# A change to a kernel

A Trainium2 kernel in Tile for eight cores. Each change is traced through the code before it is run; then its result is given, and at the end why.

## The inputs

From the reference program:

~~~python
kernel_name = 'mk_macaron_d2_jaxref_r8_66591e'
~~~

The reference program's inputs, by name, type and shape, before any split over the cores:

~~~text
L0_attn_x: bfloat16 [2, 1024, 128]
L0_attn_Wq: bfloat16 [1024, 128]
L0_attn_Wk: bfloat16 [1024, 128]
L0_attn_Wv: bfloat16 [1024, 128]
L0_attn_Wo: bfloat16 [128, 1024]
L0_ffn_weight: bfloat16 [128, 128]
L0_ffn_bias: bfloat16 [128]
L0_ffn_delta_w: bfloat16 [128, 4]
L0_ffn_delta_act: bfloat16 [1]
L1_attn_W_qkv: bfloat16 [128, 384]
L1_attn_b_qkv: bfloat16 [384]
L1_attn_W_proj: bfloat16 [128, 128]
L1_attn_b_proj: bfloat16 [128]
L1_ffn_gate_w: bfloat16 [16, 128]
L1_ffn_Wg: bfloat16 [16, 512, 128]
L1_ffn_Wu: bfloat16 [16, 512, 128]
L1_ffn_Wd: bfloat16 [16, 128, 512]
L1_ffn_Sg: bfloat16 [256, 128]
L1_ffn_Su: bfloat16 [256, 128]
L1_ffn_Sd: bfloat16 [128, 256]
~~~

## The kernel

This version passes the check below. Parts that the changes do not touch are left out, as marked.

~~~python
import math
import ml_dtypes
import numpy as np
import concourse.bass as bass
from concourse import mybir
ALU = mybir.AluOpType
ACT = mybir.ActivationFunctionType
AX = mybir.AxisListType
F32 = mybir.dt.float32
BF16 = mybir.dt.bfloat16
F16 = mybir.dt.float16
F32R = mybir.dt.float32r
I32 = mybir.dt.int32
LN2 = math.log(2.0)
CORES = [list(range(8))]
SHIFTS = [25, 20, 15, 10, 5]
def input_shard_spec():
    c8 = ("core_a", "core_b", "hbm")
    return {
        "L0_attn_x": (None, c8, None),
        "L0_attn_Wq": (c8, None),
        "L0_attn_Wk": (c8, None),
        "L0_attn_Wv": (c8, None),
        "L0_attn_Wo": (None, c8),
        "L1_ffn_Wg": (c8, None, None),
        "L1_ffn_Wu": (c8, None, None),
        "L1_ffn_Wd": (c8, None, None),
    }
def _bf(a):
    return np.asarray(a, np.float32).astype(ml_dtypes.bfloat16)
def _split3(v):
    v = np.asarray(v, np.float64)
    out = []
    for _ in range(3):
        p = np.asarray(v).astype(np.float16).astype(np.float64)
        out.append(p)
        v = v - p
    return out
BF_COLS = {}
F_COLS = {}
def _pack(parts, cols):
    off = 0
    mats = []
    for name, m in parts:
        full = np.zeros((128, m.shape[1]), np.float64)
        full[: m.shape[0]] = m
        cols[name] = (off, m.shape[0], m.shape[1])
        off += m.shape[1]
        mats.append(full)
    return np.concatenate(mats, 1)
def _tables():
    k = np.arange(128)
    ident = np.eye(128)
    tri = (k[None, :] >= k[:, None]).astype(float)
    strict = (k[:, None] < k[None, :]).astype(float)
    n = np.arange(64)
    grp, ex = n // 32, n % 2
    til = (n % 4) // 2 * 8 + (n % 32) // 4
# ... lines 59 to 62 left out
    )
    thr = np.arange(128)
    thrmask = (np.arange(64)[None] == (thr // 64 * 32 + (thr % 64) // 2)[:, None]).astype(float)
    blk1 = (thr[:, None] // 64 == np.arange(2)[None]).astype(float)
    blk2 = ((thr[:, None] // 32 == np.arange(4)[None]) & (thr[:, None] % 32 < 8)).astype(float)
    tri65 = np.concatenate([prefix.astype(float), np.ones((1, 64))], 0)
    iota = np.tile(np.arange(256)[None], (128, 1))
    bf = _pack(
        [
            ("ident", ident),
            ("tri", tri),
            ("strict", strict),
            ("negi", -1024.0 * ident),
            ("ones", np.ones((128, 128))),
            ("iota", iota),
            ("tri65", tri65),
            ("thrmask", thrmask),
            ("thrmaskh", -0.5 * thrmask),
            ("blk1", blk1),
            ("blk2", blk2),
        ],
        BF_COLS,
    )
    e_of, thr_of, ch_of = k // 64, (k % 64) // 2, k % 2
    rows = np.arange(32)
    sel = np.concatenate(
        [
            ((rows[:, None] // 2 == 8 * ch_of[None] + j) & (rows[:, None] % 2 == e_of[None])).astype(float)
            for j in range(8)
        ],
        1,
    )
    own_e = np.concatenate([np.arange(64)[None] // 32 == e_of[:, None]], 1).astype(float)
    pick = np.stack([(k == 0), (k == 64)], 1).astype(float)
    ccol = np.stack([(k % 64) + 64 * j for j in range(4)], 1)
    f = _pack(
        [
            ("identf", ident),
            ("nhalf", np.full((128, 2), -0.5)),
            ("one16", np.ones((128, 32))),
            ("sel", sel),
            ("lastown", (thr_of[:, None] + 1) * 2.0**-23),
            ("lastrow", own_e * (np.arange(64)[None] % 32 + 1) * 2.0**-23),
            ("onesf", np.ones((128, 128))),
            ("pick", pick),
# ... lines 108 to 110 left out
    )
    own = np.stack([thr_of << sh for sh in SHIFTS], 1)
    row = np.stack([(own_e * (np.arange(64)[None] % 32)).astype(np.int64) << sh for sh in SHIFTS], 1)
    ints = np.concatenate([own, row.reshape(128, -1)], 1).astype(np.int32)
    return bf, f, ints
def _alibi():
    slopes = np.array([2.0 ** (-0.5 * (h + 1)) for h in range(16)])
    t = np.arange(1024)
    qc = np.zeros((8, 128, 1024))
    kc = np.zeros((8, 128, 1024))
    eh = np.zeros((8, 128, 2, 128))
    i = np.arange(128)
    dmin = np.minimum(i[:, None] - i[None, :], 0)
    for c in range(8):
        for g in range(4):
# ... lines 126 to 128 left out
            for r, p in enumerate(_split3(sl * t)):
                kc[c, base + r] = p
                qc[c, base + r] = 1.0
            for r, p in enumerate(_split3(-sl * t)):
                qc[c, base + 3 + r] = p
                kc[c, base + 3 + r] = 1.0
        for h in range(2):
            eh[c, :, h] = np.exp(slopes[2 * c + h] * dmin)
    return np.concatenate([qc, kc, eh.reshape(8, 128, 256)], 2).astype(np.float16)
class Kern:
    def __init__(self, tc, ins, outs):
        self.tc, self.nc, self.ins, self.outs = tc, tc.nc, ins, outs
    def bf(self, name):
        o, r, w = BF_COLS[name]
        return self.cbf[0:r, o : o + w]
    def f(self, name):
        o, r, w = F_COLS[name]
        return self.cf[0:r, o : o + w]
    def gather(self, dst, src):
        with self.tc.collective(replica_groups=CORES, shared_outs=[dst[:]], sems=1) as cc:
            (recv,) = cc.sems
            cc.remote_dma_broadcast_einops(dst[:], src[:], remote_sem=recv, repeat="R p f -> S p R f")
            cc.wait_inc(recv, 16, acquire=[dst[:]])
    def alltoall(self, dst, src):
        with self.tc.collective(replica_groups=CORES, shared_outs=[dst[:]], sems=1) as cc:
            (recv,) = cc.sems
            cc.remote_dma_broadcast_einops(dst[:], src[:], remote_sem=recv, rearrange="R p S f -> S p R f")
            cc.wait_inc(recv, 16, acquire=[dst[:]])
    def setup(self):
        nc, C, ins = self.nc, self.C, self.ins
        self.x = self.W.tile([128, 2, 128], F32, name="x0", tag="x0", bufs=1)
        self.xin = C.tile([128, 2, 128], BF16, name="xin")
        nc.sync.dma_start(out=self.xin[:], in_=ins["L0_attn_x"][:, :, :].rearrange("t p d -> p t d"))
        small = C.tile([128, 8], BF16, name="small")
        self.small = small
        nc.scalar.dma_start(out=small[:, 0:4], in_=ins["L0_ffn_delta_w"][:, :])
        nc.scalar.dma_start(out=small[:, 4:5], in_=ins["L0_ffn_delta_act"][None, :].to_broadcast([128, 1]))
        self.wq0 = C.tile([128, 128], BF16, name="wq0")
        nc.sync.dma_start(out=self.wq0[:], in_=ins["L0_ffn_weight"][:, :])
        self.cf = C.tile([128, self.tb_f.shape[1]], F32, name="cf")
        self.cbf = C.tile([128, self.tb_bf.shape[1]], BF16, name="cbf")
        nc.sync.dma_start(out=self.cf[:, 0:162], in_=self.tb_f[:, 0:162])
        nc.sync.dma_start(out=self.cbf[:], in_=self.tb_bf[:, :])
        self.bias0 = C.tile([1, 128], BF16, name="bias0")
        nc.scalar.dma_start(out=self.bias0[:], in_=ins["L0_ffn_bias"][None, :])
        nc.vector.tensor_copy(out=self.x[:], in_=self.xin[:])
        self.id16 = C.tile([128, 128], F16, name="id16")
        nc.vector.tensor_copy(out=self.id16[:], in_=self.bf("ident"))
        self.rawa = C.tile([128, 4, 128], BF16, name="rawa")
        for i, w in enumerate(("Wq", "Wk", "Wv", "Wo")):
            nc.sync.dma_start(out=self.rawa[:, i, :], in_=ins["L0_attn_" + w][:, :])
    def setup_late(self):
        nc, C, ins = self.nc, self.C, self.ins
        raw = self.W.tile([128, 16, 2, 256], BF16, name="rawm", tag="sel", bufs=1)
        raw = raw[:].rearrange("p a b c -> p (a b c)")[:, 0:3072]
        raw = raw.rearrange("p (e i t d) -> p e i t d", e=2, i=3, t=4)
        for e in range(2):
            for i, w in enumerate(("Wg", "Wu")):
                nc.sync.dma_start(out=raw[:, e, i], in_=ins["L1_ffn_" + w][e].rearrange("(t p) d -> p t d", p=128))
            nc.sync.dma_start(out=raw[:, e, 2], in_=ins["L1_ffn_Wd"][e].rearrange("d (t i) -> d t i", i=128))
        raws = C.tile([128, 3, 2, 128], BF16, name="raws")
        for i, w in enumerate(("Sg", "Su")):
            nc.sync.dma_start(out=raws[:, i], in_=ins["L1_ffn_" + w].rearrange("(t p) d -> p t d", p=128))
        nc.sync.dma_start(out=raws[:, 2], in_=ins["L1_ffn_Sd"].rearrange("d (t i) -> d t i", i=128))
        rawg = C.tile([16, 128], BF16, name="rawg")
        nc.sync.dma_start(out=rawg[:], in_=ins["L1_ffn_gate_w"][:, :])
        self.raw, self.raws, self.rawg = raw, raws, rawg
        nf = self.tb_f.shape[1]
        nc.sync.dma_start(out=self.cf[:, 162:nf], in_=self.tb_f[:, 162:nf])
        self.ints = C.tile([128, self.tb_i.shape[1]], I32, name="ints")
        nc.sync.dma_start(out=self.ints[:], in_=self.tb_i[:, :])
        pid = nc.sync.partition_id()
        self.al = C.tile([128, 2304], F16, name="al")
        nc.sync.dma_start(out=self.al[:], in_=self.tb_al[bass.ds(pid * 128, 128), :])
        wqkv = ins["L1_attn_W_qkv"]
        bqkv = ins["L1_attn_b_qkv"]
        self.wpad = C.tile([128, 2, 2, 32], BF16, name="wpad")
        nc.gpsimd.memset(self.wpad[:], 0.0)
        self.bcol = C.tile([128, 2], BF16, name="bcol")
        nc.gpsimd.memset(self.bcol[:], 0.0)
        for i in range(2):
            for h in range(2):
                nc.sync.dma_start(out=self.wpad[:, i, h, 0:8], in_=wqkv[:, bass.ds(pid * 16 + (128 * i + 8 * h), 8)])
            for g in range(4):
                nc.sync.dma_start(
                    out=self.bcol[32 * g : 32 * g + 8, i : i + 1],
                    in_=bqkv[bass.ds(pid * 16 + (128 * i + 8 * (g % 2)), 8)][:, None],
                )
        self.wv2 = C.tile([128, 16], BF16, name="wv2")
        nc.sync.dma_start(out=self.wv2[:], in_=wqkv[:, bass.ds(pid * 16 + 256, 16)])
        self.bv2 = C.tile([128, 16], BF16, name="bv2")
        nc.sync.dma_start(out=self.bv2[:], in_=bqkv[bass.ds(pid * 16 + 256, 16)][None, :].to_broadcast([128, 16]))
        self.wproj = C.tile([128, 128], BF16, name="wproj")
        nc.sync.dma_start(out=self.wproj[:], in_=ins["L1_attn_W_proj"][:, :])
        self.bproj = C.tile([1, 128], BF16, name="bproj")
        nc.sync.dma_start(out=self.bproj[:], in_=ins["L1_attn_b_proj"][None, :])
    def prep_moe_weights(self):
        nc, C = self.nc, self.C
        ident = self.bf("ident")
        self.wT = C.tile([128, 2, 3, 512], BF16, name="wT")
        for e in range(2):
            for i in range(3):
                ps = self.P.tile([128, 4, 128], BF16, name="pst", tag="t")
                for t in range(4):
                    nc.tensor.transpose(ps[:, t, :], self.raw[:, e, i, t, :], ident)
                nc.vector.tensor_copy(out=self.wT[:, e, i, :], in_=ps[:].rearrange("p a b -> p (a b)"))
        self.sT = C.tile([128, 3, 2, 128], BF16, name="sT")
        for i in range(3):
            ps = self.P.tile([128, 2, 128], BF16, name="pst2", tag="t")
            for t in range(2):
                nc.tensor.transpose(ps[:, t, :], self.raws[:, i, t, :], ident)
            nc.vector.tensor_copy(out=self.sT[:, i], in_=ps[:])
        self.gT = C.tile([128, 16], BF16, name="gT")
        ps = self.P.tile([128, 16], BF16, name="pst3", tag="t")
        nc.tensor.transpose(ps[:], self.rawg[:], ident[0:16, 0:16])
        nc.vector.tensor_copy(out=self.gT[:], in_=ps[:])
    def layernorm(self, x, out):
        nc, W = self.nc, self.W
        nt = x.shape[1]
        st = W.tile([128, nt, 6], F32, name="st", tag=f"st{nt}", bufs=2)
        mv = W.tile([128, nt, 2], F32, name="mv", tag=f"mv{nt}", bufs=2)
        for t in range(nt):
            nc.vector.bn_stats(out=st[:, t, :], in_=x[:, t, :])
            nc.vector.bn_aggr(out=mv[:, t, :], in_=st[:, t, :])
        rs = W.tile([128, 2, nt], F32, name="rs", tag=f"rs{nt}", bufs=2)
        nc.vector.tensor_scalar(out=rs[:, 0, :], in0=mv[:, :, 1], scalar1=1e-5, scalar2=None, op0=ALU.add)
        nc.gpsimd.tensor_tensor(out=rs[:, 1, :], in0=rs[:, 0, :], in1=self.f("nhalf")[:, 0:nt], op=ALU.pow)
        for t in range(nt):
            nc.vector.tensor_scalar(
                out=out[:, t, :], in0=x[:, t, :], scalar1=mv[:, t, 0:1], scalar2=rs[:, 1, t : t + 1],
                op0=ALU.subtract, op1=ALU.mult,
            )
    def transpose_split(self, xn, dst, t):
        nc = self.nc
        ps = self.P.tile([128, 128], F32, name="psts", tag="t")
        nc.tensor.transpose(ps[:], xn, self.f("identf"))
        nc.scalar.copy(out=dst[:, 0, t, :], in_=ps[:])
        nc.vector.tensor_tensor(out=dst[:, 1, t, :], in0=ps[:], in1=dst[:, 0, t, :], op=ALU.subtract)
    def quant(self, x, nb, out, inv_mul, scale_mul, tag):
        nc, W = self.nc, self.W
        def t(shape, dt, n):
            return W.tile(shape, dt, name=tag + n, tag="q" + n + str(nb), bufs=2)
# ... lines 271 to 278 left out
        nc.vector.reciprocal(out=inv[:], in_=p2[:])
        def mul(o, a, m):
            if isinstance(m, float) or m.shape[1] == 1:
                nc.vector.tensor_scalar(out=o, in0=a, scalar1=m, scalar2=None, op0=ALU.mult)
            else:
                nc.vector.tensor_tensor(out=o, in0=a, in1=m, op=ALU.mult)
        mul(inv[:], inv[:], inv_mul)
        sc = t([128, nb], F32, "sc")
        mul(sc[:], p2[:], scale_mul)
        xs = t([128, nb, 32], F32, "xs")
        nc.vector.tensor_tensor(out=xs[:], in0=x, in1=inv[:].unsqueeze(2).to_broadcast([128, nb, 32]), op=ALU.mult)
        nc.vector.tensor_scalar(out=xs[:], in0=xs[:], scalar1=6.0, scalar2=-6.0, op0=ALU.min, op1=ALU.max)
        ab = t([128, nb, 32], F32, "ab")
        nc.vector.tensor_scalar(
            out=ab[:].bitcast(I32), in0=xs[:].bitcast(I32), scalar1=0x7F800000, scalar2=None, op0=ALU.bitwise_and
        )
        nc.vector.tensor_scalar(out=ab[:], in0=ab[:], scalar1=1.0, scalar2=6291456.0, op0=ALU.max, op1=ALU.mult)
        big = t([128, nb, 32], F32, "big")
        nc.vector.tensor_tensor(out=big[:], in0=xs[:], in1=ab[:], op=ALU.add)
        nc.vector.tensor_tensor(out=xs[:], in0=big[:], in1=ab[:], op=ALU.subtract)
        nc.vector.tensor_tensor(out=out, in0=xs[:], in1=sc[:].unsqueeze(2).to_broadcast([128, nb, 32]), op=ALU.mult)
    def prep_qffn(self):
        nc, C = self.nc, self.C
        th = C.tile([128, 5], F32, name="th")
        nc.scalar.activation(out=th[:], in_=self.small[:, 0:5], func=ACT.Tanh, scale=4.0)
        dp = C.tile([128, 5], F32, name="dp")
        nc.scalar.activation(out=dp[:], in_=th[:], func=ACT.Exp, scale=0.5 * LN2)
        dm = C.tile([128, 5], F32, name="dm")
# ... lines 307 to 309 left out
        ws = C.tile([128, 5], F32, name="ws")
# ... lines 311 to 313 left out
        wf = C.tile([128, 4, 32], F32, name="wf")
        nc.vector.tensor_copy(out=wf[:].rearrange("p a b -> p (a b)"), in_=self.wq0[:])
        wq = C.tile([128, 4, 32], F32, name="wqq")
        self.quant(wf[:], 4, wq[:], dm[:, 0:4], ws[:, 0:4], "w")
        ps = self.P.tile([128, 128], F32, name="pswq", tag="t")
        nc.tensor.transpose(ps[:], wq[:].rearrange("p a b -> p (a b)"), self.f("identf"))
        self.wqT = C.tile([128, 2, 128], BF16, name="wqT")
        nc.vector.tensor_copy(out=self.wqT[:, 0, :], in_=ps[:])
        nc.vector.tensor_tensor(out=self.wqT[:, 1, :], in0=ps[:], in1=self.wqT[:, 0, :], op=ALU.subtract)
        self.hbias = C.tile([1, 128], BF16, name="hbias")
        nc.vector.tensor_scalar(out=self.hbias[:], in0=self.bias0[:], scalar1=0.5, scalar2=None, op0=ALU.mult)
    def qffn(self, x, out):
        nc, W = self.nc, self.W
        nt = x.shape[1]
        nb = 4 * nt
        xn = W.tile([128, nt, 128], F32, name="xnq", tag=f"xnq{nt}", bufs=2)
        self.layernorm(x, xn)
        y = W.tile([128, nt, 128], BF16, name="yq", tag=f"yq{nt}", bufs=2)
        self.quant(
            xn[:].rearrange("p t (b i) -> p (t b) i", i=32), nb, y[:].rearrange("p t (b i) -> p (t b) i", i=32),
            self.ainv, 0.25, "a",
        )
        ps = self.P.tile([128, nt, 128], BF16, name="pstr", tag="t")
        for t in range(nt):
            nc.tensor.transpose(ps[:, t, :], y[:, t, :], self.bf("ident"))
        yT = W.tile([128, nt, 128], BF16, name="yT", tag=f"yT{nt}", bufs=2)
        nc.scalar.copy(out=yT[:], in_=ps[:])
        ps = self.P.tile([128, nt, 128], F32, name="psf", tag="t")
        for t in range(nt):
            for i in range(2):
                nc.tensor.matmul(ps[:, t, :], yT[:, t, :], self.wqT[:, i, :], start=(i == 0), stop=False)
            nc.tensor.matmul(ps[:, t, :], self.bf("ones")[0:1, :], self.hbias[:], start=False, stop=True)
        nc.vector.tensor_tensor(out=out, in0=ps[:], in1=x, op=ALU.add)
    def prep_attn1(self):
        nc, C = self.nc, self.C
        ps = self.P.tile([128, 3, 128], BF16, name="psw", tag="t")
        for i in range(3):
            nc.tensor.transpose(ps[:, i, :], self.rawa[:, i, :], self.bf("ident"))
        self.waT = C.tile([128, 3, 128], BF16, name="waT")
        nc.vector.tensor_copy(out=self.waT[:], in_=ps[:])
        self.wo = C.tile([65, 2, 129], BF16, name="wo")
        nc.gpsimd.memset(self.wo[:], 0.0)
        nc.gpsimd.memset(self.wo[64:65, :, 128:129], 1.0)
        ps = self.P.tile([64, 2, 128], BF16, name="pswo", tag="t")
        for h in range(2):
            nc.tensor.transpose(ps[:, h, :], self.rawa[:, 3, 64 * h : 64 * h + 64], self.bf("ident"))
        nc.vector.tensor_copy(out=self.wo[0:64, :, 0:128], in_=ps[:])
        self.v1 = C.tile([128, 16, 2, 65], F32R, name="v1")
# ... lines 362 to 364 left out
    def attn1_qkv(self, x):
        nc, W, P = self.nc, self.W, self.P
        xn = W.tile([128, 2, 128], F32, name="xna", tag="xna", bufs=1)
        self.layernorm(x, xn)
        xT = W.tile([128, 2, 2, 128], F16, name="xTa", tag="xTa", bufs=1)
        for t in range(2):
            self.transpose_split(xn[:, t, :], xT, t)
        allT = W.tile([128, 8, 512], F16, name="allT", tag="allT", bufs=1)
        self.gather(allT, xT[:].rearrange("p h t d -> p (h t d)"))
        self.at = allT[:].rearrange("p r (h t d) -> p r h t d", h=2, t=2)
        qk = W.tile([128, 2, 2048], F32, name="qk1", tag="big", bufs=1)
        return qk[:, 0, :], qk[:, 1, :]
    def attn1_proj(self, b, qT, kT):
        nc, P, at = self.nc, self.P, self.at
        for c in range(2):
            ps = P.tile([128, 2, 512], F32, name="psqk", tag="mm")
            for i in (1, 0):
                for hl in range(2):
                    nc.tensor.matmul(
                        ps[:, i, :], self.waT[:, i, :], at[:, 4 * c : 4 * c + 4, hl, b, :],
                        start=(hl == 0), stop=(hl == 1),
                    )
            lo = 1024 * b + 512 * c
            if b == 0:
                nc.scalar.copy(out=kT[:, lo : lo + 512], in_=ps[:, 1])
            else:
                nc.vector.tensor_copy(out=kT[:, lo : lo + 512], in_=ps[:, 1])
            nc.vector.tensor_copy(out=qT[:, lo : lo + 512], in_=ps[:, 0])
            ps = P.tile([128, 4, 2, 64], F32, name="psv", tag="t")
            for t in range(4):
                for hl in range(2):
                    nc.tensor.matmul(
                        ps[:, t].rearrange("p a b -> p (a b)"), at[:, 4 * c + t, hl, b, :], self.waT[:, 2, :],
                        start=(hl == 0), stop=(hl == 1),
                    )
            dst = self.v1[:, 8 * b + 4 * c : 8 * b + 4 * c + 4, :, 0:64]
            if b == 0:
                nc.scalar.copy(out=dst, in_=ps[:])
            else:
                nc.vector.tensor_copy(out=dst, in_=ps[:])
    def attn1_batch(self, b, qT, kT, x, out):
        nc, W, P = self.nc, self.W, self.P
        send = W.tile([128, 8, 128], F32, name="send", tag="asend", bufs=2)
        for qc in range(2):
            self.attn1_chunk(b, qc, qT, kT, send)
            if (b, qc) == (0, 0):
                self.attn1_proj(1, qT, kT)
        recv = W.tile([128, 8, 128], F32, name="recv", tag="arecv", bufs=2)
        self.alltoall(recv, send)
        sm = W.tile([128, 128], F32, name="asum", tag="asum", bufs=2)
        nc.vector.tensor_reduce(out=sm[:], in_=recv[:].rearrange("p r d -> p d r"), axis=AX.X, op=ALU.add)
        nc.vector.tensor_tensor(out=out[:, 0, :], in0=sm[:], in1=x[:, 0, :], op=ALU.add)
    def attn1_chunk(self, b, qc, qT, kT, send):
        nc, W, P = self.nc, self.W, self.P
        q0 = 512 * qc
        units = [[(kb, q0, 512, 0)] for kb in range(4 * qc)]
        d = 4 * qc
        units += [
            [(d, q0, 512, 0)],
            [(d + 1, q0 + 128, 384, 0), (d + 3, q0 + 384, 128, 384)],
            [(d + 2, q0 + 256, 256, 0)],
        ]
        last = d + 2
        acc = [P.tile([65, 512], F32, name=f"acc{h}", tag="o") for h in range(2)]
        for segs in units:
            n = sum(s[2] for s in segs)
            ps = P.tile([128, 2, 512], F32, name="pss", tag="mm")
            for kb, qs, w, off in segs:
                for h in range(2):
                    nc.tensor.matmul(
                        ps[:, h, off : off + w],
                        kT[64 * h : 64 * h + 64, 1024 * b + 128 * kb : 1024 * b + 128 * kb + 128],
                        qT[64 * h : 64 * h + 64, 1024 * b + qs : 1024 * b + qs + w],
                        start=True, stop=True,
                    )
            th = W.tile([128, 2, 512], F32, name="tanh", tag="tanh", bufs=2)
            nc.scalar.activation(out=th[:, :, 0:n], in_=ps[:, :, 0:n], func=ACT.Tanh, scale=1.0 / 400.0)
            pr = W.tile([128, 2, 512], F32R, name="pr", tag="pr", bufs=4)
            nc.scalar.activation(out=pr[:, :, 0:n], in_=th[:, :, 0:n], func=ACT.Exp, scale=50.0)
            for kb, qs, w, off in segs:
                if kb * 128 == qs:
                    for h in range(2):
                        nc.gpsimd.tensor_tensor(
                            out=pr[:, h, off : off + 128], in0=pr[:, h, off : off + 128], in1=self.bf("tri"),
                            op=ALU.mult,
                        )
            for kb, qs, w, off in segs:
                for h in range(2):
                    nc.tensor.matmul(
                        acc[h][:, qs - q0 : qs - q0 + w], self.v1[:, 8 * b + kb, h, :], pr[:, h, off : off + w],
                        start=(kb == 0), stop=(kb == last), skip_group_check=True,
                    )
        hi = W.tile([65, 2, 512], BF16, name="ohi", tag="ohi", bufs=2)
        lo = W.tile([65, 2, 512], BF16, name="olo", tag="olo", bufs=2)
        for h in range(2):
            of = W.tile([65, 512], F32, name="of", tag="of", bufs=3)
            nc.vector.tensor_copy(out=of[:], in_=acc[h][:])
            nc.vector.tensor_copy(out=hi[:, h, :], in_=of[:])
            nc.gpsimd.tensor_tensor(out=lo[:, h, :], in0=of[:], in1=hi[:, h, :], op=ALU.subtract)
        for j in range(4):
            pw = P.tile([128, 2, 129], F32, name="pwo", tag="t")
            for h in range(2):
                for i, src in enumerate((hi, lo)):
                    nc.tensor.matmul(
                        pw[:, h, :], src[:, h, 128 * j : 128 * j + 128], self.wo[:, h, :],
                        start=(i == 0), stop=(i == 1), skip_group_check=True,
                    )
            rc = W.tile([128, 2, 1], F32, name="rc", tag="rc", bufs=2)
            nc.vector.reciprocal(out=rc[:], in_=pw[:, :, 128:129])
            tmp = W.tile([128, 128], F32, name="wtmp", tag="wtmp", bufs=2)
            nc.vector.tensor_scalar(out=tmp[:], in0=pw[:, 0, 0:128], scalar1=rc[:, 0], scalar2=None, op0=ALU.mult)
            nc.vector.scalar_tensor_tensor(
                out=send[:, 4 * qc + j, :], in0=pw[:, 1, 0:128], scalar=rc[:, 1], in1=tmp[:],
                op0=ALU.mult, op1=ALU.add,
            )
    def attn2_qkv(self, x):
        nc, W, P = self.nc, self.W, self.P
        xn = W.tile([128, 2, 128], F32, name="xna2", tag="xna", bufs=1)
        self.layernorm(x, xn)
        pst = P.tile([128, 2, 128], F32, name="pst2a", tag="t")
        xT = W.tile([128, 256], F16, name="xTa2", tag="xTa2", bufs=1)
        for t in range(2):
            nc.tensor.transpose(pst[:, t, :], xn[:, t, :], self.f("identf"))
        nc.vector.tensor_copy(out=xT[:], in_=pst[:].rearrange("p a b -> p (a b)"))
        allT = W.tile([128, 8, 256], F16, name="allT2", tag="allT", bufs=1)
# ... lines 490 to 492 left out
        for i in range(2):
            ps = P.tile([128, 2, 512], F32, name="psqk2", tag="mm")
# ... lines 495 to 500 left out
            t = W.tile([128, 1024], F16, name=f"qk2{i}", tag=f"qk2{i}", bufs=1)
            nc.vector.scalar_tensor_tensor(
                out=t[:], in0=ps[:].rearrange("p a b -> p (a b)"), scalar=self.bcol[:, i : i + 1],
                in1=self.al[:, 1024 * i : 1024 * i + 1024], op0=ALU.add, op1=ALU.add,
            )
            qk.append(t)
        qT, kT = qk
        v2 = W.tile([128, 16, 2, 9], F16, name="v2", tag="v2", bufs=1)
        nc.gpsimd.memset(v2[:, :, :, 8:9], 1.0)
        pv = P.tile([128, 16, 2, 8], F32, name="psv2", tag="t")
        for t in range(16):
# ... lines 512 to 515 left out
        for h in range(2):
            nc.vector.tensor_tensor(
                out=v2[:, :, h, 0:8], in0=pv[:, :, h, :],
                in1=self.bv2[:, 8 * h : 8 * h + 8].unsqueeze(1).to_broadcast([128, 16, 8]), op=ALU.add,
            )
        return qT, kT, v2
    def attn2_batch(self, b, qT, kT, v2, x, out):
        nc, W, P = self.nc, self.W, self.P
        eh = self.al[:, 2048:2304].rearrange("p (h t) -> p h t", h=2)
        send = W.tile([128, 8, 2, 8], F16, name="send2", tag="send2", bufs=2)
        for qc in range(2):
            acc = P.tile([128, 4, 2, 9], F32, name="acc2", tag="o")
            first = True
            for sb in range(8):
                ps = P.tile([128, 2, 512], F32, name="pss2", tag="mm")
# ... lines 531 to 541 left out
                pr = W.tile([128, 2, 512], BF16, name="pr2", tag="pr2", bufs=3)
# ... lines 543 to 555 left out
            rc = W.tile([128, 4, 2, 1], F32, name="rc2", tag="rc2", bufs=2)
# ... lines 557 to 561 left out
        recv = W.tile([128, 8, 16], F16, name="recv2", tag="recv2", bufs=2)
        self.alltoall(recv, send[:].rearrange("p s h d -> p s (h d)"))
        pt = P.tile([128, 128], F16, name="pty", tag="t")
        nc.tensor.transpose(pt[:], recv[:].rearrange("p r f -> p (r f)"), self.id16[:])
        yT = W.tile([128, 128], F16, name="yT2", tag="yT2", bufs=2)
        nc.vector.tensor_copy(out=yT[:], in_=pt[:])
        ps = P.tile([128, 128], F32, name="psy", tag="t")
        nc.tensor.matmul(ps[:], yT[:], self.wproj[:], start=True, stop=False)
        nc.tensor.matmul(ps[:], self.bf("ones")[0:1, :], self.bproj[:], start=False, stop=True)
        nc.vector.tensor_tensor(out=out[:, 0, :], in0=ps[:], in1=x[:, 0, :], op=ALU.add)
    def moe(self, x, out):
        nc, W, P = self.nc, self.W, self.P
        ident = self.bf("ident")
        ones = self.bf("ones")
        xn = W.tile([128, 2, 128], F32, name="xnm", tag="xna", bufs=1)
        self.layernorm(x, xn)
        xs = W.tile([128, 256], F16, name="xsm", tag="xsm", bufs=1)
        nc.gpsimd.tensor_copy(out=xs[:], in_=xn[:].rearrange("p t d -> p (t d)"))
        xall = W.tile([128, 8, 256], F16, name="xall", tag="xall", bufs=1)
        self.gather(xall, xs)
        xT2 = W.tile([128, 2, 2, 128], F16, name="xTm", tag="xTa", bufs=1)
# ... lines 583 to 585 left out
        pl = P.tile([128, 2, 16], F32, name="pl", tag="t")
# ... lines 587 to 589 left out
        mx = W.tile([128, 2, 1], F32, name="mx", tag="mx", bufs=2)
        nc.vector.tensor_reduce(out=mx[:], in_=pl[:], axis=AX.X, op=ALU.max)
        lg = W.tile([128, 2, 16], F32, name="lg", tag="lg", bufs=2)
        nc.vector.tensor_tensor(out=lg[:], in0=pl[:], in1=mx[:].to_broadcast([128, 2, 16]), op=ALU.subtract)
        nc.scalar.activation(out=lg[:], in_=lg[:], func=ACT.Exp)
        nc.vector.tensor_reduce(out=mx[:], in_=lg[:], axis=AX.X, op=ALU.add)
        nc.vector.reciprocal(out=mx[:], in_=mx[:])
        sc = W.tile([128, 8, 2, 2], F32, name="sc", tag="sc", bufs=2)
        nc.vector.tensor_tensor(
            out=sc[:].rearrange("p s t e -> p t s e"), in0=lg[:].rearrange("p t (s e) -> p t s e", e=2),
            in1=mx[:].unsqueeze(3).to_broadcast([128, 2, 8, 2]), op=ALU.mult,
        )
        scol = W.tile([128, 8, 4], F32, name="scol", tag="scol", bufs=1)
        self.alltoall(scol, sc[:].rearrange("p s t e -> p s (t e)"))
        sflat = scol[:].rearrange("p r f -> p (r f)")
        pt = P.tile([32, 128], F32, name="ptr", tag="t")
        nc.tensor.transpose(pt[:], sflat, self.f("identf"))
        sT = W.tile([32, 128], F32, name="srt", tag="srt", bufs=1)
        nc.vector.tensor_copy(out=sT[:], in_=pt[:])
        pr = P.tile([128, 2, 512], F32, name="prow", tag="mm")
        for j in range(8):
            nc.tensor.matmul(
                pr[:, j // 4, 128 * (j % 4) : 128 * (j % 4) + 128], self.f("sel")[0:32, 128 * j : 128 * j + 128],
                sT[:], start=True, stop=True,
            )
        rows = W.tile([128, 2, 512], F32, name="rows", tag="rows", bufs=1)
        nc.vector.tensor_copy(out=rows[:, 0], in_=pr[:, 0])
        nc.scalar.copy(out=rows[:, 1], in_=pr[:, 1])
        nr = len(SHIFTS)
        own = self.ints[:, 0:nr]
        rowt = self.ints[:, nr : 65 * nr].rearrange("p (r t) -> p r t", t=64)
        cand, crow, base = own[:, 0:1], rowt[:, 0, :], None
        junk = W.tile([128, 1024], BF16, name="junk", tag="junk", bufs=1)
        for r in range(nr + 1):
            last = r == nr
            cnt = W.tile([128, 2], F16, name="cnt", tag="cnt", bufs=2)
            ch = 1024 if last else 512
            nc.vector.tensor_scalar(
                out=junk[:, 0:ch], in0=rows[:].rearrange("p a b -> p (a b)")[:, 0:ch], scalar1=cand.bitcast(F32),
                scalar2=None, op0=ALU.is_ge, op1=ALU.add, accum_out=cnt[:, 0:1],
            )
            if not last:
                with nc.allow_low_precision("sums of up to 512 signs are exact in fp16"):
                    nc.scalar.activation(
                        out=junk[:, 512:1024], in_=rows[:, 1], func=ACT.Sign, scale=-1.0, bias=cand.bitcast(F32),
                        accum_out=cnt[:, 1:2],
                    )
            pc = P.tile([128, 64], F32, name="pc", tag="t")
            nc.tensor.matmul(
                pc[:], cnt[:, 0:1].to_broadcast([128, 128]), self.bf("thrmask"), start=True, stop=last
            )
            if not last:
                nc.tensor.matmul(
                    pc[:], cnt[:, 1:2].to_broadcast([128, 128]), self.bf("thrmaskh"), start=False, stop=True
                )
            fl = W.tile([128, 64], F32, name="fl", tag="fl", bufs=2)
            nc.vector.scalar_tensor_tensor(
                out=fl[:], in0=pc[:], scalar=255.5 if last else -256.75, in1=crow.bitcast(F32),
                op0=ALU.is_ge, op1=ALU.mult,
            )
            base = W.tile([128, 1], F32, name="base", tag="base", bufs=2)
            nc.vector.tensor_reduce(out=base[:], in_=fl[:], axis=AX.X, op=ALU.max)
            bi = base[:].bitcast(I32)
            if r < nr - 1:
                ncand = W.tile([128, 1], I32, name="ncand", tag="ncand", bufs=2)
                nc.vector.tensor_tensor(out=ncand[:], in0=own[:, r + 1 : r + 2], in1=bi, op=ALU.bitwise_or)
                ncrow = W.tile([128, 64], I32, name="ncrow", tag="ncrow", bufs=2)
# ... lines 657 to 660 left out
            elif r < nr:
                ulp = W.tile([128, 1], I32, name="ulp", tag="ulp", bufs=2)
                nc.vector.tensor_scalar(out=ulp[:], in0=bi, scalar1=0x7F800000, scalar2=None, op0=ALU.bitwise_and)
                uf = ulp[:].bitcast(F32)
                ncand = W.tile([128, 1], F32, name="ncandf", tag="ncandf", bufs=2)
# ... lines 666 to 668 left out
                ncrow = W.tile([128, 64], F32, name="ncrowf", tag="ncrowf", bufs=2)
# ... lines 670 to 673 left out
        prhs = W.tile([128, 2], F32, name="prhs", tag="prhs", bufs=2)
        nc.vector.tensor_scalar(out=prhs[:], in0=self.f("pick"), scalar1=base[:], scalar2=None, op0=ALU.mult)
        pth = P.tile([128, 2], F32, name="pth", tag="t")
        nc.tensor.matmul(pth[:], self.f("onesf"), prhs[:], start=True, stop=True)
        thr = W.tile([128, 2], F32, name="thr", tag="thr", bufs=2)
# ... lines 679 to 681 left out
        mk = W.tile([128, 2, 16, 2], BF16, name="mk", tag="mk", bufs=1)
# ... lines 683 to 685 left out
        ptot = P.tile([64, 1], F32, name="ptot", tag="t")
# ... lines 687 to 689 left out
        ppos = P.tile([128, 64], F32, name="ppos", tag="t")
# ... lines 691 to 693 left out
        pos = W.tile([128, 32], F32, name="pos", tag="pos", bufs=1)
# ... lines 695 to 697 left out
        posb = W.tile([128, 16, 2], BF16, name="posb", tag="posb", bufs=1)
        nc.vector.tensor_copy(out=posb[:].rearrange("p t e -> p (t e)"), in_=pos[:])
        sbf = W.tile([128, 32], F16, name="sbf", tag="sbf", bufs=1)
        nc.vector.tensor_copy(out=sbf[:], in_=sflat)
        sel = W.tile([128, 16, 2, 256], BF16, name="sel", tag="sel", bufs=1)
        pg = P.tile([128, 512], F32, name="pg", tag="o")
# ... lines 704 to 714 left out
        xg = W.tile([128, 512], F16, name="xg", tag="xg", bufs=1)
        nc.scalar.copy(out=xg[:, 0:256], in_=pg[:, 0:256])
        nc.vector.tensor_copy(out=xg[:, 256:512], in_=pg[:, 256:512])
        selT = W.tile([128, 4, 2048], BF16, name="selT", tag="big", bufs=1)
        prow = W.tile([128, 2048], BF16, name="posrow", tag="allT", bufs=1)
        for q in range(4):
            pp = P.tile([128, 4, 128], F32, name="pp", tag="t")
# ... lines 722 to 733 left out
        psh = P.tile([128, 2, 2, 256], F32, name="psh", tag="mm")
# ... lines 735 to 737 left out
        sg = W.tile([128, 2, 256], F16, name="sg", tag="sg", bufs=1)
        nc.scalar.activation(out=sg[:], in_=psh[:, 0], func=ACT.Gelu)
        sh = W.tile([128, 2, 256], F16, name="sh", tag="sh", bufs=1)
        nc.vector.tensor_tensor(out=sh[:], in0=psh[:, 1], in1=sg[:], op=ALU.mult)
        hT = W.tile([128, 2, 4, 256], F16, name="hT", tag="hT", bufs=1)
        for e in range(2):
            pgu = []
            for i in range(2):
                ps = P.tile([128, 4, 256], F32, name=f"pgu{i}", tag="mm")
# ... lines 747 to 752 left out
            ge = W.tile([128, 4, 256], F16, name="ge", tag="ge", bufs=2)
            nc.scalar.activation(out=ge[:], in_=pgu[0][:], func=ACT.Gelu)
            nc.vector.tensor_tensor(out=hT[:, e], in0=pgu[1][:], in1=ge[:], op=ALU.mult)
        pw = P.tile([128, 4], F32, name="pw", tag="t")
# ... lines 757 to 764 left out
        wcol = W.tile([128, 4], F32, name="wcol", tag="wcol", bufs=1)
        nc.vector.tensor_copy(out=wcol[:], in_=pw[:])
        po = P.tile([128, 4, 128], F32, name="po", tag="o")
# ... lines 768 to 775 left out
        eo = W.tile([128, 4, 128], F16, name="eo", tag="eo", bufs=1)
# ... lines 777 to 779 left out
        msend = W.tile([128, 8, 256], F16, name="msend", tag="send", bufs=1)
        for q in range(4):
            ps = P.tile([128, 4, 128], F32, name="psc", tag="t")
# ... lines 783 to 794 left out
        recv = W.tile([128, 8, 256], F16, name="mrecv", tag="recv", bufs=1)
        self.alltoall(recv, msend)
        pf = P.tile([128, 2, 128], F32, name="pf", tag="o")
# ... lines 798 to 809 left out
        nc.vector.scalar_tensor_tensor(
            out=flat(out), in0=flat(pf[:]), scalar=0.5, in1=flat(x), op0=ALU.mult, op1=ALU.add
        )
    def finish(self, x):
        nc, W = self.nc, self.W
        xb = W.tile([128, 256], BF16, name="xb", tag="xb", bufs=1)
        nc.vector.tensor_copy(out=xb[:], in_=x.rearrange("p t d -> p (t d)"))
        every = W.tile([128, 8, 256], BF16, name="every", tag="recv", bufs=1)
        self.gather(every, xb)
        ev = every[:].rearrange("p r (t d) -> p r t d", t=2)
        for t, eng in ((0, nc.sync), (1, nc.scalar)):
            eng.dma_start(out=self.outs[0][t].rearrange("(r p) d -> p r d", p=128), in_=ev[:, :, t, :])
    def debug(self, name, x):
        if "dbg_" + name in self.ins:
            self.nc.sync.dma_start(out=self.ins["dbg_" + name][:, :], in_=x)
    def run(self):
        tc, nc = self.tc, self.nc
        bf, f, ints = _tables()
        self.tb_bf = nc.inline_tensor(_bf(bf), name="tb_bf")
        self.tb_f = nc.inline_tensor(f.astype(np.float32), name="tb_f")
        self.tb_i = nc.inline_tensor(ints, name="tb_i")
        self.tb_al = nc.inline_tensor(_alibi().reshape(1024, 2304), name="tb_al")
        with (
            tc.tile_pool(name="const", bufs=1) as self.C,
            tc.tile_pool(name="work", bufs=2) as self.W,
            tc.tile_pool(name="psum", bufs=2, space=bass.MemoryType.PSUM) as self.P,
        ):
            self.setup()
            self.setup_late()
            self.totb = self.C.tile([65, 128], BF16, name="totb")
            nc.gpsimd.memset(self.totb[64:65, :], 1024.0)
            self.prep_qffn()
            newx = lambda n: self.W.tile([128, 2, 128], F32, name=n, tag=n, bufs=1)
            dbg = lambda n, z: self.debug(n, z[:].rearrange("p t d -> p (t d)"))
            x1 = newx("x1")
            self.qffn(self.x[:], x1[:])
            dbg("x1", x1)
            self.prep_attn1()
            qT, kT = self.attn1_qkv(x1[:])
            x2, x3 = newx("x2"), newx("x3")
            self.prep_moe_weights()
            self.attn1_proj(0, qT, kT)
            for b in range(2):
                self.attn1_batch(b, qT, kT, x1[:, b : b + 1], x2[:, b : b + 1])
                self.qffn(x2[:, b : b + 1], x3[:, b : b + 1])
            dbg("x2", x2)
            dbg("x3", x3)
            x4 = newx("x4")
            self.moe(x3[:], x4[:])
            dbg("x4", x4)
            x5 = newx("x5")
            qT, kT, v2 = self.attn2_qkv(x4[:])
            for b in range(2):
                self.attn2_batch(b, qT, kT, v2, x4[:, b : b + 1], x5[:, b : b + 1])
            dbg("x5", x5)
            x6 = newx("x6")
            self.moe(x5[:], x6[:])
            self.finish(x6[:])
def kernel(tc, ins, outs):
    Kern(tc, ins, outs).run()
~~~

## The check

Each version is built for the chip and then run in the instruction-level simulator with its race detector on. The run must end, and the outputs must be finite and agree with the reference within bounds. A version can fail by a data race, a semaphore race, a deadlock, NaN or inf, wrong values, a read of memory that it has not written, or a refusal by the build. The simulator fills memory that was never written with NaN and refuses most reads of bytes that still belong to an earlier tile. Tile gives a tile its slot at its first write; tiles of one tag take their slots in the order in which the code first writes them, while other ready work may be reordered; a deadlock over slots is found when the kernel is built.

## Change 1, to the kernel above

~~~diff
--- before.py
+++ after.py
@@ -67,6 +67,15 @@
     blk2 = ((thr[:, None] // 32 == np.arange(4)[None]) & (thr[:, None] % 32 < 8)).astype(float)
     tri65 = np.concatenate([prefix.astype(float), np.ones((1, 64))], 0)
     iota = np.tile(np.arange(256)[None], (128, 1))
+    e_of, thr_of, ch_of = k // 64, (k % 64) // 2, k % 2
+    rows = np.arange(96) % 32
+    sel = np.concatenate(
+        [
+            ((rows[:, None] // 2 == 8 * ch_of[None] + j) & (rows[:, None] % 2 == e_of[None])).astype(float)
+            for j in range(8)
+        ],
+        1,
+    )
     bf = _pack(
         [
             ("ident", ident),
@@ -78,19 +87,11 @@
             ("tri65", tri65),
             ("thrmask", thrmask),
             ("thrmaskh", -0.5 * thrmask),
+            ("sel", sel),
             ("blk1", blk1),
             ("blk2", blk2),
         ],
         BF_COLS,
-    )
-    e_of, thr_of, ch_of = k // 64, (k % 64) // 2, k % 2
-    rows = np.arange(32)
-    sel = np.concatenate(
-        [
-            ((rows[:, None] // 2 == 8 * ch_of[None] + j) & (rows[:, None] % 2 == e_of[None])).astype(float)
-            for j in range(8)
-        ],
-        1,
     )
     own_e = np.concatenate([np.arange(64)[None] // 32 == e_of[:, None]], 1).astype(float)
     pick = np.stack([(k == 0), (k == 64)], 1).astype(float)
@@ -98,9 +99,7 @@
     f = _pack(
         [
             ("identf", ident),
-            ("nhalf", np.full((128, 2), -0.5)),
             ("one16", np.ones((128, 32))),
-            ("sel", sel),
             ("lastown", (thr_of[:, None] + 1) * 2.0**-23),
             ("lastrow", own_e * (np.arange(64)[None] % 32 + 1) * 2.0**-23),
             ("onesf", np.ones((128, 128))),
@@ -167,7 +166,7 @@
         nc.sync.dma_start(out=self.wq0[:], in_=ins["L0_ffn_weight"][:, :])
         self.cf = C.tile([128, self.tb_f.shape[1]], F32, name="cf")
         self.cbf = C.tile([128, self.tb_bf.shape[1]], BF16, name="cbf")
-        nc.sync.dma_start(out=self.cf[:, 0:162], in_=self.tb_f[:, 0:162])
+        nc.sync.dma_start(out=self.cf[:, 0:160], in_=self.tb_f[:, 0:160])
         nc.sync.dma_start(out=self.cbf[:], in_=self.tb_bf[:, :])
         self.bias0 = C.tile([1, 128], BF16, name="bias0")
         nc.scalar.dma_start(out=self.bias0[:], in_=ins["L0_ffn_bias"][None, :])
@@ -194,7 +193,7 @@
         nc.sync.dma_start(out=rawg[:], in_=ins["L1_ffn_gate_w"][:, :])
         self.raw, self.raws, self.rawg = raw, raws, rawg
         nf = self.tb_f.shape[1]
-        nc.sync.dma_start(out=self.cf[:, 162:nf], in_=self.tb_f[:, 162:nf])
+        nc.sync.dma_start(out=self.cf[:, 160:nf], in_=self.tb_f[:, 160:nf])
         self.ints = C.tile([128, self.tb_i.shape[1]], I32, name="ints")
         nc.sync.dma_start(out=self.ints[:], in_=self.tb_i[:, :])
         pid = nc.sync.partition_id()
@@ -251,8 +250,9 @@
             nc.vector.bn_stats(out=st[:, t, :], in_=x[:, t, :])
             nc.vector.bn_aggr(out=mv[:, t, :], in_=st[:, t, :])
         rs = W.tile([128, 2, nt], F32, name="rs", tag=f"rs{nt}", bufs=2)
-        nc.vector.tensor_scalar(out=rs[:, 0, :], in0=mv[:, :, 1], scalar1=1e-5, scalar2=None, op0=ALU.add)
-        nc.gpsimd.tensor_tensor(out=rs[:, 1, :], in0=rs[:, 0, :], in1=self.f("nhalf")[:, 0:nt], op=ALU.pow)
+        nc.gpsimd.tensor_scalar(
+            out=rs[:, 1, :], in0=mv[:, :, 1], scalar1=1e-5, scalar2=-0.5, op0=ALU.add, op1=ALU.pow
+        )
         for t in range(nt):
             nc.vector.tensor_scalar(
                 out=out[:, t, :], in0=x[:, t, :], scalar1=mv[:, t, 0:1], scalar2=rs[:, 1, t : t + 1],
@@ -402,19 +402,14 @@
                 nc.scalar.copy(out=dst, in_=ps[:])
             else:
                 nc.vector.tensor_copy(out=dst, in_=ps[:])
-    def attn1_batch(self, b, qT, kT, x, out):
-        nc, W, P = self.nc, self.W, self.P
-        send = W.tile([128, 8, 128], F32, name="send", tag="asend", bufs=2)
-        for qc in range(2):
-            self.attn1_chunk(b, qc, qT, kT, send)
-            if (b, qc) == (0, 0):
-                self.attn1_proj(1, qT, kT)
+    def attn1_finish(self, send, x, out):
+        nc, W = self.nc, self.W
         recv = W.tile([128, 8, 128], F32, name="recv", tag="arecv", bufs=2)
         self.alltoall(recv, send)
         sm = W.tile([128, 128], F32, name="asum", tag="asum", bufs=2)
         nc.vector.tensor_reduce(out=sm[:], in_=recv[:].rearrange("p r d -> p d r"), axis=AX.X, op=ALU.add)
         nc.vector.tensor_tensor(out=out[:, 0, :], in0=sm[:], in1=x[:, 0, :], op=ALU.add)
-    def attn1_chunk(self, b, qc, qT, kT, send):
+    def attn1_units(self, b, qc, qT, kT):
         nc, W, P = self.nc, self.W, self.P
         q0 = 512 * qc
         units = [[(kb, q0, 512, 0)] for kb in range(4 * qc)]
@@ -443,8 +438,8 @@
             nc.scalar.activation(out=pr[:, :, 0:n], in_=th[:, :, 0:n], func=ACT.Exp, scale=50.0)
             for kb, qs, w, off in segs:
                 if kb * 128 == qs:
-                    for h in range(2):
-                        nc.gpsimd.tensor_tensor(
+                    for h, eng in ((0, nc.vector), (1, nc.gpsimd)):
+                        eng.tensor_tensor(
                             out=pr[:, h, off : off + 128], in0=pr[:, h, off : off + 128], in1=self.bf("tri"),
                             op=ALU.mult,
                         )
@@ -454,13 +449,17 @@
                         acc[h][:, qs - q0 : qs - q0 + w], self.v1[:, 8 * b + kb, h, :], pr[:, h, off : off + w],
                         start=(kb == 0), stop=(kb == last), skip_group_check=True,
                     )
+        return acc
+    def attn1_tail(self, qc, acc, send, last):
+        nc, W, P = self.nc, self.W, self.P
         hi = W.tile([65, 2, 512], BF16, name="ohi", tag="ohi", bufs=2)
         lo = W.tile([65, 2, 512], BF16, name="olo", tag="olo", bufs=2)
         for h in range(2):
-            of = W.tile([65, 512], F32, name="of", tag="of", bufs=3)
-            nc.vector.tensor_copy(out=of[:], in_=acc[h][:])
-            nc.vector.tensor_copy(out=hi[:, h, :], in_=of[:])
-            nc.gpsimd.tensor_tensor(out=lo[:, h, :], in0=of[:], in1=hi[:, h, :], op=ALU.subtract)
+            if last:
+                nc.scalar.copy(out=hi[:, h, :], in_=acc[h][:])
+            else:
+                nc.vector.tensor_copy(out=hi[:, h, :], in_=acc[h][:])
+            nc.vector.tensor_tensor(out=lo[:, h, :], in0=acc[h][:], in1=hi[:, h, :], op=ALU.subtract)
         for j in range(4):
             pw = P.tile([128, 2, 129], F32, name="pwo", tag="t")
             for h in range(2):
@@ -472,7 +471,12 @@
             rc = W.tile([128, 2, 1], F32, name="rc", tag="rc", bufs=2)
             nc.vector.reciprocal(out=rc[:], in_=pw[:, :, 128:129])
             tmp = W.tile([128, 128], F32, name="wtmp", tag="wtmp", bufs=2)
-            nc.vector.tensor_scalar(out=tmp[:], in0=pw[:, 0, 0:128], scalar1=rc[:, 0], scalar2=None, op0=ALU.mult)
+            if last:
+                nc.scalar.mul(out=tmp[:], in_=pw[:, 0, 0:128], mul=rc[:, 0])
+            else:
+                nc.vector.tensor_scalar(
+                    out=tmp[:], in0=pw[:, 0, 0:128], scalar1=rc[:, 0], scalar2=None, op0=ALU.mult
+                )
             nc.vector.scalar_tensor_tensor(
                 out=send[:, 4 * qc + j, :], in0=pw[:, 1, 0:128], scalar=rc[:, 1], in1=tmp[:],
                 op0=ALU.mult, op1=ALU.add,
@@ -602,14 +606,20 @@
         scol = W.tile([128, 8, 4], F32, name="scol", tag="scol", bufs=1)
         self.alltoall(scol, sc[:].rearrange("p s t e -> p s (t e)"))
         sflat = scol[:].rearrange("p r f -> p (r f)")
-        pt = P.tile([32, 128], F32, name="ptr", tag="t")
-        nc.tensor.transpose(pt[:], sflat, self.f("identf"))
-        sT = W.tile([32, 128], F32, name="srt", tag="srt", bufs=1)
+        s3p = W.tile([128, 3, 32], BF16, name="s3p", tag="s3p", bufs=1)
+        res = W.tile([128, 32], F32, name="res", tag="res", bufs=1)
+        nc.vector.tensor_copy(out=s3p[:, 0], in_=sflat)
+        nc.vector.tensor_tensor(out=res[:], in0=sflat, in1=s3p[:, 0], op=ALU.subtract)
+        nc.vector.tensor_copy(out=s3p[:, 1], in_=res[:])
+        nc.vector.tensor_tensor(out=s3p[:, 2], in0=res[:], in1=s3p[:, 1], op=ALU.subtract)
+        pt = P.tile([96, 128], BF16, name="ptr", tag="t")
+        nc.tensor.transpose(pt[:], s3p[:].rearrange("p a b -> p (a b)"), ident)
+        sT = W.tile([96, 128], BF16, name="srt", tag="srt", bufs=1)
         nc.vector.tensor_copy(out=sT[:], in_=pt[:])
         pr = P.tile([128, 2, 512], F32, name="prow", tag="mm")
         for j in range(8):
             nc.tensor.matmul(
-                pr[:, j // 4, 128 * (j % 4) : 128 * (j % 4) + 128], self.f("sel")[0:32, 128 * j : 128 * j + 128],
+                pr[:, j // 4, 128 * (j % 4) : 128 * (j % 4) + 128], self.bf("sel")[0:96, 128 * j : 128 * j + 128],
                 sT[:], start=True, stop=True,
             )
         rows = W.tile([128, 2, 512], F32, name="rows", tag="rows", bufs=1)
@@ -849,9 +859,18 @@
             x2, x3 = newx("x2"), newx("x3")
             self.prep_moe_weights()
             self.attn1_proj(0, qT, kT)
+            sends = [self.W.tile([128, 8, 128], F32, name="send", tag="asend", bufs=2) for _ in range(2)]
             for b in range(2):
-                self.attn1_batch(b, qT, kT, x1[:, b : b + 1], x2[:, b : b + 1])
-                self.qffn(x2[:, b : b + 1], x3[:, b : b + 1])
+                one = slice(b, b + 1)
+                for qc in range(2):
+                    acc = self.attn1_units(b, qc, qT, kT)
+                    if (b, qc) == (0, 0):
+                        self.attn1_proj(1, qT, kT)
+                    self.attn1_tail(qc, acc, sends[b], (b, qc) == (1, 1))
+                    if (b, qc) == (1, 0):
+                        self.qffn(x2[:, 0:1], x3[:, 0:1])
+                self.attn1_finish(sends[b], x1[:, one], x2[:, one])
+            self.qffn(x2[:, 1:2], x3[:, 1:2])
             dbg("x2", x2)
             dbg("x3", x3)
             x4 = newx("x4")
~~~

### Trace

1. The diff, hunk by hunk.
 - `_tables`: `e_of, thr_of, ch_of, rows, sel` move above the bf16 pack. `sel` grows to 96 rows and joins `BF_COLS`. `nhalf` and `sel` leave the float table.
 - `setup`/`setup_late`: the split of the `cf` load moves from column 162 to 160.
 - `layernorm`: VectorE add plus GpSimd pow become one GpSimd `tensor_scalar` into `rs[:, 1, :]`.
 - `attn1_batch`/`attn1_chunk` become `attn1_finish`, `attn1_units` and `attn1_tail`. Tag `of` disappears. The `tri` mask is split over VectorE and GpSimd.
 - Tail: `hi` and `lo` read `acc` directly. The last tail uses ScalarE for `hi` and `tmp`.
 - `moe`: tags `s3p` and `res` are new; `ptr`/`srt` become 96 rows of bf16; the `sel` matmul becomes bf16.
 - `run`: both `send` tiles are made up front, and `qffn` of batch 0 moves after the tail of (1, 0).

2. Table names. `k = np.arange(128)` precedes the moved block. The later uses in `own_e`, `lastown` and `own` still find `e_of` and `thr_of`. `_pack` puts a (96, 1024) matrix into a 128-row frame and records (offset, 96, 1024), so `self.bf("sel")[0:96, 128*j : 128*j+128]` reaches columns 0 to 1023 for j = 0 to 7. Each entry is 0 or 1, exact in bf16. `blk1` and `blk2` shift, but `bf()` looks them up by name.

3. Float split: `identf` 128 plus `one16` 32 gives 160. The two DMAs cover 0:160 and 160:nf with no gap. The only printed use of `nhalf` was in `layernorm`, now replaced. Some lines of `quant` and `_tables` are left out, so no more is said of them. `cf` loses 1026 columns (4104 bytes) and `cbf` gains 2048 bytes; with `of` (6144 bytes) gone, SBUF use falls.

4. `layernorm`. Is `rs[:, 0, :]` read unwritten? The consumer is `scalar2=rs[:, 1, t : t + 1]`, and the new instruction writes all of `rs[:, 1, :]`, shape [128, nt] from `mv[:, :, 1]` of the same shape. Half 0 is never read. The value is (var + 1e-5)^-0.5 as before. Operands lie in SBUF, so GpSimd may touch them; the removed code already ran `ALU.pow` there. The Trainium skill does not say which ops a GpSimd `tensor_scalar` takes, so a small build risk remains. VectorE's reads of `rs` get a cross-engine wait from Tile's tracking.

5. `tri` mask. For h = 0 VectorE rewrites `pr[:, 0, off:off+128]`; for h = 1 GpSimd rewrites `pr[:, 1, ...]`. The regions are disjoint. VectorE's two SBUF inputs both start at partition 0, so the different-quadrant hang does not apply. The following matmul reads `pr[:, h, off:off+w]`, and Tile orders it behind the engine that masked that half. Output dtype F32R is unchanged.

6. Tail operands. `lo = acc - hi` has `acc[h]` in PSUM and `hi` in SBUF. The Trainium skill's PSUM page allows a VectorE instruction one PSUM tensor input, and this has exactly one. Numerically `of` was a plain fp32 copy of `acc`, so hi and lo keep their values. GpSimd never sees PSUM; its old subtract is gone.

7. Last tail, two engines on one bank? `nc.scalar.copy` reads `acc[h]`; VectorE then reads `acc[h]` for `lo`, but needs `hi`, so it follows. `acc[0]` and `acc[1]` each fill 512 × 4 = 2048 bytes, one bank each. In `pw`, `nc.scalar.mul` needs `rc`, which VectorE's reciprocal of `pw` produces, and `scalar_tensor_tensor` needs `tmp`. So the three reads of one `pw` bank form a data chain. `rc[:, 0]` is [128, 1], a valid per-partition scale for ScalarE.

8. PSUM slots. `mm` 2 × 4096, `t` 2 × 2048 and `o` 2 × 2048 bytes make 8 banks, unchanged. Can (0, 0) stall, with `acc` held in `o` while `attn1_proj(1)` runs? That projection takes `mm` (psqk) and `t` (psv) only, evacuated by VectorE copies into `kT`, `qT` and `v1`. It never waits on `o`. Afterwards the tail takes `t` four times, and the `acc` tiles of (0, 1) wait for the tail's reads of `acc` from (0, 0), which stand earlier.

9. `qffn` move. Order of writes: b = 0 runs qc 0 and 1, then `attn1_finish(sends[0], ...)` writes `x2[:, 0:1]`. At b = 1, qc = 0, `self.qffn(x2[:, 0:1], x3[:, 0:1])` reads it, after its producer in program order. Its `t` tiles `pstr` and `psf` lie between the tails of (1, 0) and (1, 1); they wait on collective 0, which needs nothing later. No cycle over `t`. Finally `finish` for b = 1 writes `x2[:, 1:2]` and the last `qffn` consumes it. Both halves of `x3` precede `moe`.

10. `sends`. Both tiles use tag `asend` with two slots; the first write of sends[0] is in tail (0, 0), of sends[1] in tail (1, 0). All eight blocks `4*qc + j` (0 to 3, then 4 to 7) are written before each `alltoall`. Every core issues the collectives in the same order.

11. Score split. s3p[0] = bf16(s), res = s - s3p[0], s3p[1] = bf16(res), s3p[2] = res - s3p[1]. In units of the fp32 last bit, s has 24 bits, the residual at most 2^15, the next at most 2^7, so three bf16 pieces hold s exactly. All three `s3p` slices are written before the transpose.

12. Shapes: [128, 96] bf16 with the bf16 `ident` yields `ptr` [96, 128] bf16, a dense even run of 128 per partition. Row a*32 + c holds piece a of column c, and `rows = np.arange(96) % 32` selects the same c in each piece. Each output sums three terms. Could fp32 addition round? Hi plus mid is a multiple of 2^8 last-bit units, exact, and adding lo gives s itself. Another order could round only near a binade edge.

13. The eight matmuls into `pr` write disjoint columns with `start=True`. Clearing the bank's bits hurts nothing, because none accumulates later.

14. Weighing: no fault was found. The riskiest new access is the early `qffn` read of `x2[:, 0:1]`, closed by `attn1_finish(sends[b], ...)` at the end of trip b = 0; next come the exactness of the split and the GpSimd `tensor_scalar` with pow. A pass is forecast, with a build refusal as the main leftover risk.

Verdict before the run: it passes the check (chance of passing: 85 in 100).

### Result

The version was refused by the build.

~~~text
AssertionError: tensor_scalar on nc.gpsimd: op0=add and op1=pow must each be one of bypass, add, subtract, mult, max, min, is_equal, is_gt, is_ge, is_le, is_lt, the Pool engine's TENSOR_SCALAR op set (neuron-cc: NCC_IXCG966 "Instruction engine check failed (Pool)"; a bit-vector op pair is a Vector-engine-only form there, NCC_IBIR766). not_equal and the bit-vector ops run on nc.vector.tensor_scalar; divide, pow, mod and abs_max on neither engine's tensor_scalar
~~~

## Trying a fix

The message refuses the new `nc.gpsimd.tensor_scalar` in `layernorm`: its pair is `op0=ALU.add`, `op1=ALU.pow`. `add` is in the Pool engine's listed set, `pow` is not, and the message says that `pow` is on neither engine's `tensor_scalar`. Step 4 left this as a small build risk and leaned on the removed `pow`, but that one was a `tensor_tensor`. Moving the line to VectorE would therefore fail too. A repair that keeps `pow` has to supply the exponent as a tensor operand again. The change also dropped `nhalf` from the float table, so restoring the call alone would look up a missing name. A [128, 2] constant filled with -0.5 supplies it and leaves the table and the split at 160 alone. No other printed `tensor_scalar` uses `pow`.

~~~diff
--- before.py
+++ after.py
@@ -167,4 +167,6 @@
         self.cf = C.tile([128, self.tb_f.shape[1]], F32, name="cf")
         self.cbf = C.tile([128, self.tb_bf.shape[1]], BF16, name="cbf")
+        self.nhalf = C.tile([128, 2], F32, name="nhalf")
+        nc.gpsimd.memset(self.nhalf[:], -0.5)
         nc.sync.dma_start(out=self.cf[:, 0:160], in_=self.tb_f[:, 0:160])
         nc.sync.dma_start(out=self.cbf[:], in_=self.tb_bf[:, :])
@@ -251,7 +253,6 @@
             nc.vector.bn_aggr(out=mv[:, t, :], in_=st[:, t, :])
         rs = W.tile([128, 2, nt], F32, name="rs", tag=f"rs{nt}", bufs=2)
-        nc.gpsimd.tensor_scalar(
-            out=rs[:, 1, :], in0=mv[:, :, 1], scalar1=1e-5, scalar2=-0.5, op0=ALU.add, op1=ALU.pow
-        )
+        nc.gpsimd.tensor_scalar(out=rs[:, 0, :], in0=mv[:, :, 1], scalar1=1e-5, scalar2=None, op0=ALU.add)
+        nc.gpsimd.tensor_tensor(out=rs[:, 1, :], in0=rs[:, 0, :], in1=self.nhalf[:, 0:nt], op=ALU.pow)
         for t in range(nt):
             nc.vector.tensor_scalar(
~~~

The add stands alone in an allowed `tensor_scalar`, and the `pow` is the `tensor_tensor` form that the first kernel already built. `nt` is 1 or 2, so `nhalf[:, 0:nt]` fits, and the memset in `setup` precedes every `layernorm`. Both Pool instructions use the same partitions, and Tile tracks `rs` between them. The new tile costs 8 bytes a partition before padding. The refusal may have hidden a later fault in the moved tail or the bf16 score split, though the trace found none. Chance of passing: 84 in 100.

The patched version passed the check.

The build now accepts the pair of Pool instructions and the simulator's outputs agree with the reference; the patched version was not run on a chip. The patch cures the fault: `pow` is computed in a form the build takes. It gives up the single fused instruction of `layernorm` and adds a small tile and a memset. Putting `nhalf` back in the float table, with the split at column 162, was another place to mend.

## Why change 1 failed

For `pow` in a `tensor_scalar` the instruction form decides the case, whichever of the two engines runs it: the build's message gives the Pool engine's op set for `tensor_scalar`, which lacks `pow`, and says that neither engine's `tensor_scalar` takes it. Before the change, `layernorm` kept only the add in a `tensor_scalar` and gave the power to a `tensor_tensor` with `nhalf` as its second operand, a form which that rule does not restrict.

On a chip. The build refuses this version, so no program exists and nothing reaches a chip.

The trace in hindsight. Step 4 went wrong. It visited the right line and wrote "so GpSimd may touch them; the removed code already ran `ALU.pow` there". That carried a licence from `tensor_tensor` to `tensor_scalar`, two instructions with separate op sets, on the ground that engine and op were the same. It then left the choice of ops open and closed the matter as "a small build risk".

The printed code held a hint: the old `layernorm` spent a table constant, `nhalf`, to give `pow` a tensor operand. An exponent of -0.5 as a scalar would have been simpler, and no `tensor_scalar` printed in the kernel before the change uses `pow`. The hint suggests the limit; the op list itself stands only in the message. The patched version brings the tensor operand back, filled by a memset.

Step 12 gives a false reason: hi plus mid need not be a multiple of 2^8 last-bit units, because mid rounds a residual of at most 2^15 units to 8 bits and so has a step of at most 2^7, finer for smaller residuals. The sum is still exact, since it is a whole number of units no larger than 2^24. Step 14's ranking put the `qffn` move above the line that failed.

To carry over. When a change folds an op into another instruction form, check that op against the set allowed for the new form on that engine; that the same engine ran the op in a `tensor_tensor` does not show that its `tensor_scalar` takes it.
